# A change to a kernel

A Trainium2 kernel in raw Bass. Each change is traced through the code before it is run; then its result is given, and at the end why.

## The inputs

From the reference program:

~~~python
kernel_name = 'mk_adj_resnorm_d2_adj_r2_1b96e1'
~~~

The reference program's inputs, by name, type and shape:

~~~text
x: float32 [16, 512, 256]
adj: float32 [16, 512, 512]
nodemask: bool [16, 512]
L0_gnn_W_qkv: float32 [256, 1536]
L0_gnn_W_out: float32 [512, 256]
L0_gnn_b_out: float32 [256]
L1_gnn_Wv: float32 [256, 256]
L1_gnn_bv: float32 [256]
L1_gnn_aw: float32 [512, 1]
L1_gnn_ab: float32 [1]
L1_gnn_Wk: float32 [3, 256, 256]
L1_gnn_bk: float32 [3, 256]
~~~

## The kernel

This version passes the check below. Parts that the changes do not touch are left out, as marked.

~~~python
from contextlib import ExitStack
import concourse.bass as bass
from concourse import mybir
P = 128
F32 = mybir.dt.float32
F32R = mybir.dt.float32r
BF16 = mybir.dt.bfloat16
U8 = mybir.dt.uint8
ALU = mybir.AluOpType
ACT = mybir.ActivationFunctionType
HEADS = 8
DH = 64
GAIN = 0.33
SCORE_SCALE = DH ** -0.5
SLOPE = 0.2
EPS_NORM = 1e-5
EPS_SUM = 1e-12
MASKED = 1e30
LOWEST = -3.0e38
LAYER0_JOBS = [
    (-3, "x_transpose", 0), (-3, "x_transpose", 1), (-2, "query", 0), (-2, "key", 0),
    (0, "value", 0), (1, "value", 1), (2, "value", 2), (3, "value", 3),
    (5, "query", 1), (6, "key", 1), (13, "query", 2), (14, "key", 2), (21, "query", 3), (22, "key", 3),
    (26, "mixed_value", 0), (27, "mixed_value", 1),
    (28, "adj_transpose", 0), (29, "adj_transpose", 1), (30, "adj_transpose", 2), (31, "adj_transpose", 3),
    (34, "adj_product", 0), (35, "adj_product", 1), (35, "adj_product", 2), (35, "adj_product", 3),
    (37, "out_product", 0), (37, "out_product", 1)]
LAYER1_JOBS = [
    (3, "x1_transpose", 0), (4, "x1_transpose", 1),
    (7, "hop0", 0), (7, "hop0", 1), (8, "hop0", 2), (8, "hop0", 3), (9, "source_score", 0),
    (10, "hop12", 0), (11, "hop12", 1), (12, "hop12", 2), (15, "hop12", 3),
    (17, "diffuse2", 0), (18, "diffuse2", 1), (19, "diffuse2", 2), (20, "diffuse2", 3),
    (23, "diffuse1", 0), (24, "diffuse1", 1), (25, "diffuse1", 2), (25, "diffuse1", 3)]
LAYER0_SIDE = [(30, "edge_split", 0), (31, "edge_split", 1), (32, "edge_split", 2), (33, "edge_split", 3),
               (29, "head_split", 0), (29, "head_split", 1), (33, "head_split", 2), (36, "head_split", 3)]
LAYER1_SIDE = [(0, "moments0", 0), (1, "normalize0", 0),
               (10, "edge_score", 0), (10, "edge_score", 1), (11, "alpha_exp", 0), (11, "alpha_exp", 1),
               (12, "alpha_split", 0), (12, "alpha_split", 1), (12, "edge_score", 2), (12, "edge_score", 3),
               (13, "alpha_exp", 2), (13, "alpha_exp", 3), (14, "alpha_split", 2), (14, "alpha_split", 3),
               (21, "hop1_split", 0), (22, "hop1_split", 1), (27, "moments1", 0), (28, "normalize1", 0)]
SPLITS = ("x_transpose", "query", "key", "value", "mixed_value", "x1_transpose", "hop12",
          "edge_split", "head_split", "alpha_split", "hop1_split")
RING = 3
SLOTS = range(-3, 38)
UNITS_END = 32
class Plan:
    def __init__(self, layer0, layer1, offset):
        jobs = (LAYER0_JOBS if layer0 else []) + (LAYER1_JOBS if layer1 else [])
        side = (LAYER0_SIDE if layer0 else []) + (LAYER1_SIDE if layer1 else [])
        self.jobs = sorted(jobs, key=lambda j: j[0])
        self.layer0, self.layer1 = layer0, layer1
        self.slots = {slot: [j[1:] for j in self.jobs if j[0] == slot] for slot in SLOTS}
        self.side = {slot: [j[1:] for j in side if j[0] == slot] for slot in SLOTS}
        self.order = {j[1:]: n for n, j in enumerate(self.jobs)}
        self.bank = {j[1:]: (n + offset) % RING for n, j in enumerate(self.jobs)}
        self.taken = {slot: [] for slot in SLOTS}
        for slot, *j in self.jobs:
            self.taken[slot + 1 if 0 <= slot < UNITS_END else slot].append(tuple(j))
        split = [j for slot in SLOTS for j in self.side[slot] + self.taken[slot] if j[0] in SPLITS]
        self.split = {j: n for n, j in enumerate(split)}
FULL = Plan(True, True, 0)
FIRST = Plan(True, False, (-len(LAYER0_JOBS)) % RING)
LAST = Plan(False, True, 0)
assert len(FULL.jobs) % RING == 0
class Signal:
    def __init__(self, sem, first, full):
        self.sem, self.first, self.full = sem, first, full
    def total(self, step, count, unit=1):
        if isinstance(step, int):
            return ((0 if step == 0 else self.first + (step - 1) * self.full) + count) * unit
        assert self.first + count > 0, "a wait on a register must be on a value above zero"
        return step * (self.full * unit) + (self.first - self.full + count) * unit
    def wait(self, eng, step, count, unit=1):
        value = self.total(step, count, unit)
        if not isinstance(value, int) or value > 0:
            eng.wait_ge(self.sem, value)
def graph_layers(nc, x, adj, nodemask, w_qkv, w_out, b_out, w_v, b_v, att_w, att_b, w_k, b_k, out):
    B, N, D = x.shape
    NT = N // P
    KT = D // P
    HD = HEADS * DH
    HT = HD // P
    PAIRS = HEADS // 2
    UNITS = HEADS * NT
    HOPS = w_k.shape[0]
    BUFS = 3
    assert UNITS == UNITS_END and NT == 4 and KT == 2 and HT == 4 and HOPS == 3 and N == 512
    ctx = ExitStack()
    with ctx:
        def sb(name, shape, dt=F32):
            return ctx.enter_context(nc.sbuf_tensor(name, shape, dt))
        def sem(name):
            return ctx.enter_context(nc.semaphore(name))
        def every(name, count):
            return Signal(sem(name), count, count)
        def layer1_only(name, count):
            return Signal(sem(name), 0, count)
        x_in = sb("x_in", [P, NT, D])
        adj_in = sb("adj_in", [P, NT, N])
        mask_in = sb("mask_in", [P, N], U8)
        mix = sb("mix", [P, NT, D])
        x_hi, x_lo = sb("x_hi", [P, KT, N], F32R), sb("x_lo", [P, KT, N], F32R)
        q_hi, q_lo = sb("q_hi", [P, 2, N], F32R), sb("q_lo", [P, 2, N], F32R)
        k_hi, k_lo = sb("k_hi", [P, 2, N], F32R), sb("k_lo", [P, 2, N], F32R)
        value = sb("value", [P, NT, HEADS, 2, DH], F32R)
# ... lines 106 to 116 left out
        heads = sb("heads", [P, HT, N])
        adj_t = sb("adj_t", [P, NT, N])
        edge_hi, edge_lo = sb("edge_hi", [P, NT, N], F32R), sb("edge_lo", [P, NT, N], F32R)
        edge = sb("edge", [P, 2, N])
        x1 = sb("x1", [P, NT, D])
        x1_hi, x1_lo = sb("x1_hi", [P, KT, N], F32R), sb("x1_lo", [P, KT, N], F32R)
        y = sb("y", [P, NT, D])
        hop1 = sb("hop1", [P, NT, D])
        hop_hi, hop_lo = sb("hop_hi", [P, NT, D + 2], F32R), sb("hop_lo", [P, NT, D + 2], F32R)
# ... lines 126 to 146 left out
        def flat(t):
            return t[:, :, :].rearrange("p a b -> p (a b)")
# ... lines 149 to 170 left out
        bank = [ctx.enter_context(nc.psum_tensor(f"job_bank{i}", [P, 512], F32)) for i in range(RING)]
        score_bank = [ctx.enter_context(nc.psum_tensor(f"score_bank{i}", [P, 512], F32)) for i in range(2)]
        turned_bank = [ctx.enter_context(nc.psum_tensor(f"turned_bank{i}", [P, 512], F32)) for i in range(2)]
        out_bank = ctx.enter_context(nc.psum_tensor("out_bank", [P, 512], F32))
        def parts(name, index):
            slot = index % 2
            rows2 = slice(2 * index, 2 * index + 2)
            heads_at = (q_hi, q_lo) if slot == 0 else (k_hi, k_lo)
            return {
                "x_transpose": lambda: (x_hi[:, slot, :], x_lo[:, slot, :]),
                "x1_transpose": lambda: (x1_hi[:, slot, :], x1_lo[:, slot, :]),
                "query": lambda: (q_hi[:, slot, :], q_lo[:, slot, :]),
                "key": lambda: (k_hi[:, slot, :], k_lo[:, slot, :]),
                "value": lambda: (value[:, index, :, 0, :], value[:, index, :, 1, :]),
                "hop12": lambda: (hop_hi[:, index, 0:D], hop_lo[:, index, 0:D]),
                "hop1_split": lambda: (hop_hi[:, rows2, 0:D], hop_lo[:, rows2, 0:D]),
                "edge_split": lambda: (edge_hi[:, index, :], edge_lo[:, index, :]),
                "alpha_split": lambda: (edge_hi[:, index, :], edge_lo[:, index, :]),
                "head_split": lambda: tuple(t[:, index // 2, :] for t in heads_at),
            }[name]()
        def whole(plan, name, index):
            if name == "hop1_split":
                return hop1[:, 2 * index:2 * index + 2, :]
            if name in ("edge_split", "alpha_split"):
                return edge[:, index % 2, :]
            if name == "head_split":
                return heads[:, index, :]
            b = bank[plan.bank[name, index]]
            if name == "hop12":
                return b[:, D:2 * D]
            if name == "value":
                return b[:, :].rearrange("p (h d) -> p h d", h=HEADS)
            return b[:, :]
        x_loaded = every("x_loaded", 1)
        adj_loaded = every("adj_loaded", 1)
        mask_loaded = every("mask_loaded", 1)
        mask_read = every("mask_read", 1)
        row_masks_written = every("row_masks_written", 1)
        x_bias_written = every("x_bias_written", 1)
        job_done = Signal(sem("job_done"), len(FIRST.jobs), len(FULL.jobs))
        high_written = Signal(sem("high_written"), len(FIRST.split), len(FULL.split))
        split_written = Signal(sem("split_written"), len(FIRST.split), len(FULL.split))
        scores_done = every("scores_done", UNITS)
        max_written = every("max_written", UNITS)
        exp_bias_written = every("exp_bias_written", UNITS)
# ... lines 216 to 241 left out
        moments1 = layer1_only("moments1", 2 * NT + 1)
# ... lines 243 to 254 left out
        setup_dve = sem("setup_dve")
        setup_pe = sem("setup_pe")
        setup_hi = sem("setup_hi")
        def f32(t):
            return t.bitcast(F32)
        def halves(b):
            return b[:, :].rearrange("p (a d) -> p a d", a=2)
        block = ctx.enter_context(nc.Block())
        @block.sync
        def _(sp):
            for t in range(KT):
                sp.dma_start(wqkv_raw[t], w_qkv[t * P:(t + 1) * P, :]).then_inc(wqkv_loaded, 16)
            sp.dma_start(wout[:, :, :], w_out.rearrange("(t p) d -> p t d", p=P)).then_inc(wout_loaded, 16)
            sp.dma_start(wv_raw, w_v.rearrange("(t p) d -> p t d", p=P)).then_inc(wv_loaded, 16)
            for t in range(KT):
                sp.dma_start(wk_raw[:, t, :, :], w_k[:, t * P:(t + 1) * P, :].rearrange("k p d -> p k d")
                             ).then_inc(wk_loaded, 16)
            sp.dma_start(att_cols, att_w.rearrange("(g p) o -> p g o", p=P), allow_slow_non_contiguous=True
                         ).then_inc(small_loaded, 16)
            sp.dma_start(bv_cols, b_v.rearrange("(g p o) -> p g o", p=P, o=1), allow_slow_non_contiguous=True
                         ).then_inc(small_loaded, 16)
            sp.dma_start(att_b_all, att_b.rearrange("(a o) -> a o", a=1).broadcast_to([P, 1])
                         ).then_inc(small_loaded, 16)
            sp.dma_start(b_out_all[:, :], b_out.rearrange("(a d) -> a d", a=1).broadcast_to([P, D])
                         ).then_inc(small_loaded, 16)
            sp.dma_start(bk_raw, b_k.rearrange("(a k) d -> a k d", a=1).broadcast_to([P, HOPS, D])
                         ).then_inc(small_loaded, 16)
            sp.dma_start(mask_rows_u8, nodemask.rearrange("b (t p) -> (b t) p", p=P)
                         ).then_inc(mask_rows_loaded, 16)
            def loaded_once():
                sp.wait_ge(wqkv_loaded, 16 * KT)
            def load_graph(s, plan):
                loaded_once()
                if not isinstance(s, int) or s > 0:
                    last = plan.order["x_transpose", KT - 1] + 1
                    job_done.wait(sp, s - 1, last)
                    x_bias_written.wait(sp, s - 1, 1)
                rows = x[bass.ds(s, 1)].rearrange("b (t p) d -> p (b t) d", p=P)
                sp.dma_start(x_in[:, :, :], rows).then_inc(x_loaded.sem, 16)
                loaded_once()
                if not isinstance(s, int) or s > 0:
                    mask_read.wait(sp, s - 1, 1)
                else:
                    sp.wait_ge(setup_dve, MASK_ROWS_STEP)
                sp.dma_start(mask_in[:, :], nodemask[bass.ds(s, 1)].broadcast_to([P, N])
                             ).then_inc(mask_loaded.sem, 16)
                loaded_once()
                if not isinstance(s, int) or s > 0:
                    job_done.wait(sp, s - 1, plan.order["adj_transpose", NT - 1] + 1)
                else:
                    sp.wait_ge(setup_dve, SETUP_DVE_STEPS)
                sp.dma_start(adj_in[:, :, :], adj[bass.ds(s, 1)].rearrange("b (t p) n -> p (b t) n", p=P)
                             ).then_inc(adj_loaded.sem, 16)
            def store_graph(s, g):
                loaded_once()
                out_written.wait(sp, s, 1)
                sp.dma_start(out[bass.ds(g, 1)].rearrange("b (t p) d -> p (b t) d", p=P), y[:, :, :]
                             ).then_inc(out_stored.sem, 16)
            sp.sem_inc(out_stored.sem, 16)
            load_graph(0, FIRST)
            load_graph(1, FIRST)
            with sp.Fori(2, B) as s:
                load_graph(s, FULL)
                store_graph(s - 1, s - 2)
            store_graph(B - 1, B - 2)
            store_graph(B, B - 1)
            out_stored.wait(sp, B, 1, 16)
        @block.tensor
        def _(pe):
            def split_product(dst, pairs, first=True):
                for n, (a_hi, a_lo, b_hi, b_lo) in enumerate(pairs):
                    nc.tensor.matmul(dst, a_hi, b_hi, start=(n == 0), stop=False)
                    nc.tensor.matmul(dst, a_hi, b_lo, start=False, stop=False)
                    last = nc.tensor.matmul(dst, a_lo, b_hi, start=False, stop=(n == len(pairs) - 1))
                return last
# ... lines 330 to 360 left out
            def bank_read(plan, name, index):
                if name in SPLITS:
                    return split_written, plan.split[name, index] + 1
                return {"adj_transpose": edge_exp_written, "adj_product": adj_part_written,
                        "out_product": mix_written, "hop0": hop0_written, "source_score": edge_score_written,
                        "diffuse2": hop1_written, "diffuse1": hops_summed
                        }[name], NT if name == "source_score" else index + 1
            def begin(plan, s, name, index):
                n = plan.order[name, index] - RING
                if n >= 0:
                    signal, count = bank_read(plan, *plan.jobs[n][1:])
                    signal.wait(pe, s, count)
                elif not isinstance(s, int) or s > 0:
                    signal, count = bank_read(FULL, *LAYER0_JOBS[n][1:])
                    signal.wait(pe, s - 1, count)
                return bank[plan.bank[name, index]]
            def split_ready(plan, s, name, index):
                split_written.wait(pe, s, plan.split[name, index] + 1)
            def tile(index):
                return slice(index * P, (index + 1) * P)
            def job(plan, s, name, index):
                done = job_done.sem
                b = begin(plan, s, name, index)
                if name in ("x_transpose", "x1_transpose", "adj_transpose"):
                    if index == 0:
                        if name == "x_transpose":
                            x_loaded.wait(pe, s, 1, 16)
                        elif name == "adj_transpose":
                            adj_loaded.wait(pe, s, 1, 16)
                        else:
                            x1_written.wait(pe, s, NT)
                    src = {"x_transpose": x_in, "x1_transpose": x1, "adj_transpose": adj_in}[name]
                    for t in range(NT):
# ... lines 394 to 398 left out
                    last = split_product(b[:, :], [(wqkv_hi[:, t, kind, tile(index)], wqkv_lo[:, t, kind, tile(index)],
                                                    x_hi[:, t, :], x_lo[:, t, :]) for t in range(KT)])
                elif name == "value":
                    last = split_product(b[:, :], [(x_hi[:, t, tile(index)], x_lo[:, t, tile(index)],
                                                    wqkv_hi[:, t, 2, :], wqkv_lo[:, t, 2, :]) for t in range(KT)])
                elif name == "mixed_value":
                    for half in range(2):
# ... lines 406 to 415 left out
                elif name == "out_product":
                    if index == 0:
                        split_ready(plan, s, "head_split", HT - 1)
                    for half in range(2):
                        rows = tile(2 * index + half)
                        last = split_product(b[:, half * D:(half + 1) * D],
                                             [tuple(part[:, rows] for part in parts("head_split", t))
                                              + (wout_hi[:, t, :], wout_lo[:, t, :]) for t in range(HT)])
                elif name == "hop0":
                    if index == 0:
# ... lines 426 to 446 left out
            def score(s, plan, u):
                h, i = divmod(u, NT)
                pair, rows = h // 2, slice((h % 2) * DH, (h % 2 + 1) * DH)
                if i == 0 and h % 2 == 0:
                    split_ready(plan, s, "key", pair)
                max_written.wait(pe, s, u - 1)
                split_product(score_bank[u % 2][:, :],
                              [(q_hi[rows, pair % 2, tile(i)], q_lo[rows, pair % 2, tile(i)],
                                k_hi[rows, pair % 2, :], k_lo[rows, pair % 2, :])]).then_inc(scores_done.sem, 1)
            def turn(s, u):
                probs_written.wait(pe, s, u + 1)
# ... lines 458 to 461 left out
            def weigh(s, plan, h, half):
                if h == 0 and half == 0:
                    split_ready(plan, s, "value", NT - 1)
                if half == 0:
                    head_written.wait(pe, s, h)
                turned_split.wait(pe, s, NT * h + 2 * half + 2)
                cols = slice(half * 2 * P, (half + 1) * 2 * P)
                for j in range(NT):
                    both = value[:, j, h, :, :].rearrange("p a d -> p (a d)")
                    nc.tensor.matmul(out_bank[:, cols], both, turned_hi[:, j, cols], start=(j == 0), stop=False)
                    last = nc.tensor.matmul(out_bank[:, cols], both, turned_lo[:, j, cols], start=False,
                                            stop=(j == NT - 1))
                last.then_inc(half_done.sem, 1)
            def step(s, plan):
                for slot in SLOTS:
                    if plan.layer0 and 0 <= slot - 2 < UNITS:
                        turn(s, slot - 2)
                    if plan.layer0 and 0 <= slot < UNITS:
                        score(s, plan, slot)
                    for name, index in plan.slots[slot]:
                        job(plan, s, name, index)
                    h, half = divmod(slot - 5, NT)
                    if plan.layer0 and half % 2 == 0 and 0 <= h < HEADS:
                        weigh(s, plan, h, half // 2)
            step(0, FIRST)
            with pe.Fori(1, B) as s:
                step(s, FULL)
            step(B, LAST)
        @block.scalar
        def _(act):
            for t in range(KT):
                act.wait_ge(wqkv_loaded, 16 * KT)
                cols = wqkv_raw[t].rearrange("p (h i d) -> p i h d", h=HEADS, i=3)
                nc.scalar.activation(wvh[:, t, :].rearrange("p (h d) -> p h d", h=HEADS), cols[:, 2], ACT.Copy
# ... lines 496 to 514 left out
            def split(plan, s, name, index):
                if name in plan_banks:
                    job_done.wait(act, s, plan.order[name, index] + 1)
                elif name == "edge_split":
                    edge_written.wait(act, s, index + 1)
                    if index == 0 and plan.layer1:
                        job_done.wait(act, s, plan.order["diffuse1", NT - 1] + 1)
                elif name == "alpha_split":
                    alpha_written.wait(act, s, index + 1)
                elif name == "hop1_split":
                    hop1_written.wait(act, s, 2 * index + 2)
                    job_done.wait(act, s, plan.order["diffuse2", NT - 1] + 1)
                elif name == "head_split":
                    head_written.wait(act, s, 2 * index + 2)
                    scores_done.wait(act, s, UNITS - 2 * NT if index < 2 else UNITS)
                if name == "mixed_value":
                    b = bank[plan.bank[name, index]]
                    for half in range(2):
                        t = 2 * index + half
                        last = nc.scalar.activation(mixed_hi[:, t, :], b[:, half * D:(half + 1) * D], ACT.Identity,
                                                    scale=row_mask[:, t:t + 1])
                    last.then_inc(high_written.sem, 1)
                    return
                if name == "hop12":
                    nc.scalar.activation(hop1[:, index, :], bank[plan.bank[name, index]][:, 0:D], ACT.Copy)
                high, _ = parts(name, index)
                nc.scalar.activation(high, whole(plan, name, index), ACT.Copy).then_inc(high_written.sem, 1)
            plan_banks = {name for _, name, _ in LAYER0_JOBS + LAYER1_JOBS}
            def job(plan, s, name, index):
                if name in SPLITS:
                    split(plan, s, name, index)
                elif name == "adj_transpose":
                    b = bank[plan.bank[name, index]]
                    job_done.wait(act, s, plan.order[name, index] + 1)
                    nc.scalar.activation(adj_t[:, index, :], b[:, :], ACT.Copy)
                    if index >= 2:
                        split_written.wait(act, s, plan.split["edge_split", index - 2] + 1)
                    nc.scalar.activation(edge[:, index % 2, :], b[:, :], ACT.Exp, scale=-1.0
                                         ).then_inc(edge_exp_written.sem, 1)
                elif name == "edge_score":
                    job_done.wait(act, s, plan.order["source_score", 0] + 1)
                    hop0_written.wait(act, s, NT)
                    if index >= 2:
                        split_written.wait(act, s, plan.split["alpha_split", index - 2] + 1)
                    nc.scalar.activation(edge[:, index % 2, :], bank[plan.bank["source_score", 0]][:, :], ACT.Identity,
                                         bias=target_score[:, index:index + 1]).then_inc(edge_score_written.sem, 1)
                elif name == "alpha_exp":
                    leaky_written.wait(act, s, index + 1)
                    nc.scalar.activation(edge[:, index % 2, :], edge[:, index % 2, :], ACT.Exp
                                         ).then_inc(alpha_exp_written.sem, 1)
            def exponent(s, u):
                i, half = u % NT, probs[:, u % BUFS, :]
                exp_bias_written.wait(act, s, u + 1)
                nc.scalar.activation(half, half, ACT.Exp, bias=exp_bias[:, u % 2:u % 2 + 1],
                                     scale=row_scale[:, i:i + 1], accum_out=row_sum[:, i:i + 1]
                                     ).then_inc(exp_written.sem, 1)
            def turned(ap_of, u):
                return ap_of[:, :, (u % NT) * P:(u % NT + 1) * P]
            def split_turned(s, u):
                probs_turned.wait(act, s, u + 1)
                half_done.wait(act, s, u // 2 - 1)
                nc.scalar.activation(turned(turned_hi, u), turned_bank[u % 2][:, :].rearrange("p (j i) -> p j i", j=NT),
                                     ACT.Copy).then_inc(turned_high.sem, 1)
            def take_head(s, h):
                rows = slice((h % 2) * DH, (h % 2 + 1) * DH)
                half_done.wait(act, s, 2 * h + 2)
                nc.scalar.activation(heads[rows, h // 2, :], out_bank[DH:2 * DH, :], ACT.Copy
                                     ).then_inc(head_low_copied.sem, 1)
            def step(s, plan):
                for slot in SLOTS:
                    if plan.layer0 and slot % NT == 0 and 0 <= slot // NT - 2 < HEADS:
                        take_head(s, slot // NT - 2)
                    for name, index in plan.side[slot] + plan.taken[slot]:
                        job(plan, s, name, index)
                    if plan.layer0 and 0 <= slot - 2 < UNITS:
                        split_turned(s, slot - 2)
                    if plan.layer0 and 0 <= slot < UNITS:
                        exponent(s, slot)
            step(0, FIRST)
            with act.Fori(1, B) as s:
                step(s, FULL)
            step(B, LAST)
        @block.vector
        def _(dve):
            setup = [0]
            def link(instruction):
                setup[0] += 1
                instruction.then_inc(setup_dve, 1)
                dve.wait_ge(setup_dve, setup[0])
# ... lines 604 to 689 left out
            def invert_sum(s, u):
                i = u % NT
                exp_written.wait(dve, s, u + 1)
                nc.vector.reciprocal(row_inv[:, i:i + 1], row_sum[:, i:i + 1]).then_inc(inv_written.sem, 1)
            def split_turned(s, u):
                cols = slice((u % NT) * P, (u % NT + 1) * P)
                turned_high.wait(dve, s, u + 1)
                nc.vector.tensor_tensor(turned_lo[:, :, cols], turned_bank[u % 2][:, :].rearrange("p (j i) -> p j i", j=NT),
                                        f32(turned_hi[:, :, cols]), ALU.subtract).then_inc(turned_split.sem, 1)
            def take_head(s, h):
                rows = slice((h % 2) * DH, (h % 2 + 1) * DH)
                head_low_copied.wait(dve, s, h + 1)
                nc.vector.tensor_tensor(heads[rows, h // 2, :], out_bank[0:DH, :], heads[rows, h // 2, :], ALU.add
                                        ).then_inc(head_written.sem, 1)
# ... lines 704 to 713 left out
            def split(plan, s, name, index):
                high_written.wait(dve, s, plan.split[name, index] + 1)
                if name == "mixed_value":
                    b = bank[plan.bank[name, index]]
                    for half in range(2):
                        t = 2 * index + half
                        last = nc.vector.scalar_tensor_tensor(
                            out=mixed_lo[:, t, :], in0=b[:, half * D:(half + 1) * D], scalar=row_mask[:, t:t + 1],
                            in1=f32(mixed_hi[:, t, :]), op0=ALU.mult, op1=ALU.subtract)
                    last.then_inc(split_written.sem, 1)
                    return
                high, low = parts(name, index)
                nc.vector.tensor_tensor(low, whole(plan, name, index), f32(high), ALU.subtract
                                        ).then_inc(split_written.sem, 1)
# ... lines 728 to 731 left out
            def job(plan, s, name, index):
# ... lines 733 to 745 left out
                                                       rstd1[:, t:t + 1], ALU.subtract, ALU.mult)
                    last.then_inc(out_written.sem, 1)
                elif name == "edge_score":
                    half = edge[:, index % 2, :]
                    edge_score_written.wait(dve, s, index + 1)
                    nc.vector.scalar_tensor_tensor(out=half, in0=half, scalar=SLOPE, in1=half,
                                                   op0=ALU.mult, op1=ALU.max).then_inc(leaky_written.sem, 1)
                elif name == "adj_product":
                    job_done.wait(dve, s, plan.order[name, index] + 1)
                    x_bias_written.wait(dve, s, 1)
                    nc.vector.scalar_tensor_tensor(
# ... lines 757 to 795 left out
            def step(s, plan):
                if plan.layer0:
                    masks(s)
                for slot in SLOTS:
                    if plan.layer0 and 0 <= slot - 3 < UNITS:
                        split_turned(s, slot - 3)
                    if plan.layer0 and 0 <= slot < UNITS:
                        score_max(s, slot)
                    if plan.layer0 and 0 <= slot - 1 < UNITS:
                        invert_sum(s, slot - 1)
                    if plan.layer0 and slot % NT == 0 and 0 <= slot // NT - 2 < HEADS:
                        take_head(s, slot // NT - 2)
                    for name, index in plan.side[slot] + plan.taken[slot]:
                        job(plan, s, name, index)
            step(0, FIRST)
            with dve.Fori(1, B) as s:
                step(s, FULL)
            step(B, LAST)
        @block.gpsimd
        def _(pool):
            nc.gpsimd.memset(ones, 1.0).then_inc(const_written, 1)
            pool.wait_ge(const_written, 1)
            nc.gpsimd.affine_select(out=ident[:, :], in_=ones, compare_op=ALU.is_equal, fill=0.0, base=0,
                                    pattern=[[-1, P]], channel_multiplier=1).then_inc(ident_written, 1)
            pool.wait_ge(small_loaded, 16 * 5)
            pool.wait_ge(setup_dve, SETUP_DVE_STEPS)
            def reciprocal_root(s, moments, rstd, var, signal):
                moments.wait(pool, s, 2 * NT + 1)
                nc.gpsimd.tensor_tensor(rstd[:, :], var[:, :], neg_half[:, :], ALU.pow).then_inc(signal.sem, 1)
            def normalize(s, u):
                i = u % NT
                inv_written.wait(pool, s, u + 1)
                nc.gpsimd.tensor_tensor(probs[:, u % BUFS, :], probs[:, u % BUFS, :],
                                        row_inv[:, i:i + 1].broadcast_to([P, N]), ALU.mult
                                        ).then_inc(probs_written.sem, 1)
            def add_bias(s, plan, t):
                if t == 0:
                    x_loaded.wait(pool, s, 1, 16)
                    if plan.layer1:
                        x1_written.wait(pool, s, NT)
                last = nc.gpsimd.tensor_tensor(mix[:, t, :], x_in[:, t, :], b_out_all[:, :], ALU.add)
                if t == NT - 1:
                    last.then_inc(x_bias_written.sem, 1)
            def step(s, plan):
                for slot in SLOTS:
                    if plan.layer0 and 0 <= slot - 1 < UNITS:
                        normalize(s, slot - 1)
                    if plan.layer0 and 5 <= slot < 5 + NT:
                        add_bias(s, plan, slot - 5)
                    for name, index in plan.side[slot] + plan.taken[slot]:
                        half = edge[:, index % 2, :]
                        if name == "moments0":
                            reciprocal_root(s, moments0, rstd0, var0, rstd0_written)
                        elif name == "moments1":
                            reciprocal_root(s, moments1, rstd1, var1, rstd1_written)
                        elif name == "alpha_exp":
                            alpha_exp_written.wait(pool, s, index + 1)
                            nc.gpsimd.tensor_tensor(half, half, adj_t[:, index, :], ALU.mult
                                                    ).then_inc(alpha_written.sem, 1)
                        elif name == "adj_transpose":
                            edge_exp_written.wait(pool, s, index + 1)
                            nc.gpsimd.tensor_tensor(half, half, adj_t[:, index, :], ALU.add
                                                    ).then_inc(edge_written.sem, 1)
            step(0, FIRST)
            with pool.Fori(1, B) as s:
                step(s, FULL)
            step(B, LAST)
MASK_ROWS_STEP = 1
PROJ_READY_STEP = MASK_ROWS_STEP + 4 + 2 + 1 + 1 + 4 + 1
ATT_PROJ_STEP = PROJ_READY_STEP + 1 + 2 + 2 + 2
SETUP_DVE_STEPS = ATT_PROJ_STEP + 6 + 2 + 8 + 4 + 2 + 3
_INS = ['x', 'adj', 'nodemask', 'L0_gnn_W_qkv', 'L0_gnn_W_out', 'L0_gnn_b_out', 'L1_gnn_Wv', 'L1_gnn_bv',
        'L1_gnn_aw', 'L1_gnn_ab', 'L1_gnn_Wk', 'L1_gnn_bk']
def kernel(**inputs):
# ... lines 870 to 875 left out
    for name in _INS:
        a = _np.ascontiguousarray(inputs[name])
        arrays[f"in_{name}_dram"] = a
        args.append(nc.dram_tensor(f"in_{name}_dram", a.shape, _mybir.dt.from_np(a.dtype), kind="ExternalInput").ap())
    shape = inputs["x"].shape
    args.append(nc.dram_tensor("out_0_dram", shape, _mybir.dt.float32, kind="ExternalOutput").ap())
# ... lines 882 to 885 left out
~~~

## The check

Each version is built for the chip and then run in the instruction-level simulator with its race detector on. The run must end, and the outputs must be finite and agree with the reference within bounds. A version can fail by a data race, a semaphore race, a deadlock, NaN or inf, wrong values, a read of memory that it has not written, or a refusal by the build. The simulator fills memory that was never written with NaN and refuses most reads of bytes that still belong to an earlier tile.

## Change 1, to the kernel above

~~~diff
--- before.py
+++ after.py
@@ -17,35 +17,35 @@
 EPS_SUM = 1e-12
 MASKED = 1e30
 LOWEST = -3.0e38
+NEXT_JOBS = [(30, "x_transpose", 0), (31, "x_transpose", 1), (32, "query", 0), (33, "key", 0)]
 LAYER0_JOBS = [
-    (-3, "x_transpose", 0), (-3, "x_transpose", 1), (-2, "query", 0), (-2, "key", 0),
     (0, "value", 0), (1, "value", 1), (2, "value", 2), (3, "value", 3),
-    (5, "query", 1), (6, "key", 1), (13, "query", 2), (14, "key", 2), (21, "query", 3), (22, "key", 3),
-    (26, "mixed_value", 0), (27, "mixed_value", 1),
-    (28, "adj_transpose", 0), (29, "adj_transpose", 1), (30, "adj_transpose", 2), (31, "adj_transpose", 3),
+    (5, "query", 1), (6, "key", 1), (13, "query", 2), (14, "key", 2), (18, "query", 3), (19, "key", 3),
+    (24, "mixed_value", 0), (25, "mixed_value", 1),
+    (27, "adj_transpose", 0), (28, "adj_transpose", 1), (29, "adj_transpose", 2), (30, "adj_transpose", 3),
     (34, "adj_product", 0), (35, "adj_product", 1), (35, "adj_product", 2), (35, "adj_product", 3),
     (37, "out_product", 0), (37, "out_product", 1)]
 LAYER1_JOBS = [
-    (3, "x1_transpose", 0), (4, "x1_transpose", 1),
-    (7, "hop0", 0), (7, "hop0", 1), (8, "hop0", 2), (8, "hop0", 3), (9, "source_score", 0),
-    (10, "hop12", 0), (11, "hop12", 1), (12, "hop12", 2), (15, "hop12", 3),
-    (17, "diffuse2", 0), (18, "diffuse2", 1), (19, "diffuse2", 2), (20, "diffuse2", 3),
-    (23, "diffuse1", 0), (24, "diffuse1", 1), (25, "diffuse1", 2), (25, "diffuse1", 3)]
+    (4, "x1_transpose", 0), (4, "x1_transpose", 1),
+    (7, "hop0", 0), (8, "hop0", 1), (9, "hop0", 2), (10, "hop0", 3), (11, "source_score", 0),
+    (12, "hop12", 0), (15, "hop12", 1), (16, "hop12", 2), (17, "hop12", 3),
+    (20, "diffuse2", 0), (21, "diffuse2", 1), (22, "diffuse2", 2), (23, "diffuse2", 3),
+    (26, "diffuse1", 0), (27, "diffuse1", 1), (28, "diffuse1", 2), (29, "diffuse1", 3)]
 LAYER0_SIDE = [(30, "edge_split", 0), (31, "edge_split", 1), (32, "edge_split", 2), (33, "edge_split", 3),
-               (29, "head_split", 0), (29, "head_split", 1), (33, "head_split", 2), (36, "head_split", 3)]
+               (26, "head_split", 0), (27, "head_split", 1), (33, "head_split", 2), (36, "head_split", 3)]
 LAYER1_SIDE = [(0, "moments0", 0), (1, "normalize0", 0),
-               (10, "edge_score", 0), (10, "edge_score", 1), (11, "alpha_exp", 0), (11, "alpha_exp", 1),
-               (12, "alpha_split", 0), (12, "alpha_split", 1), (12, "edge_score", 2), (12, "edge_score", 3),
-               (13, "alpha_exp", 2), (13, "alpha_exp", 3), (14, "alpha_split", 2), (14, "alpha_split", 3),
-               (21, "hop1_split", 0), (22, "hop1_split", 1), (27, "moments1", 0), (28, "normalize1", 0)]
+               (12, "edge_score", 0), (12, "edge_score", 1), (13, "edge_score", 2), (13, "edge_score", 3),
+               (13, "alpha_exp", 0), (14, "alpha_exp", 1), (15, "alpha_exp", 2), (16, "alpha_exp", 3),
+               (15, "alpha_split", 0), (16, "alpha_split", 1), (17, "alpha_split", 2), (18, "alpha_split", 3),
+               (25, "hop1_split", 0), (25, "hop1_split", 1), (31, "moments1", 0), (32, "normalize1", 0)]
 SPLITS = ("x_transpose", "query", "key", "value", "mixed_value", "x1_transpose", "hop12",
           "edge_split", "head_split", "alpha_split", "hop1_split")
 RING = 3
-SLOTS = range(-3, 38)
+SLOTS = range(38)
 UNITS_END = 32
 class Plan:
-    def __init__(self, layer0, layer1, offset):
-        jobs = (LAYER0_JOBS if layer0 else []) + (LAYER1_JOBS if layer1 else [])
+    def __init__(self, layer0, layer1, following, offset):
+        jobs = (LAYER0_JOBS if layer0 else []) + (LAYER1_JOBS if layer1 else []) + (NEXT_JOBS if following else [])
         side = (LAYER0_SIDE if layer0 else []) + (LAYER1_SIDE if layer1 else [])
         self.jobs = sorted(jobs, key=lambda j: j[0])
         self.layer0, self.layer1 = layer0, layer1
@@ -55,21 +55,30 @@
         self.bank = {j[1:]: (n + offset) % RING for n, j in enumerate(self.jobs)}
         self.taken = {slot: [] for slot in SLOTS}
         for slot, *j in self.jobs:
-            self.taken[slot + 1 if 0 <= slot < UNITS_END else slot].append(tuple(j))
+            self.taken[slot + 1 if slot < UNITS_END else slot].append(tuple(j))
         split = [j for slot in SLOTS for j in self.side[slot] + self.taken[slot] if j[0] in SPLITS]
         self.split = {j: n for n, j in enumerate(split)}
-FULL = Plan(True, True, 0)
-FIRST = Plan(True, False, (-len(LAYER0_JOBS)) % RING)
-LAST = Plan(False, True, 0)
+FULL = Plan(True, True, True, 0)
 assert len(FULL.jobs) % RING == 0
+FIRST = Plan(True, False, True, -len(LAYER0_JOBS + NEXT_JOBS))
+BEFORE = Plan(False, False, True, -len(LAYER0_JOBS + 2 * NEXT_JOBS))
+FINAL = Plan(True, True, False, 0)
+LAST = Plan(False, True, False, len(FINAL.jobs))
+BEFORE.previous, FIRST.previous, FULL.previous, FINAL.previous, LAST.previous = None, BEFORE, FULL, FULL, FINAL
+assert [j[1:] for j in FIRST.jobs[-RING:]] == [j[1:] for j in FULL.jobs[-RING:]]
+assert not any(j[1] in SPLITS for j in FULL.jobs[-RING:])
 class Signal:
-    def __init__(self, sem, first, full):
-        self.sem, self.first, self.full = sem, first, full
+    def __init__(self, sem, before, first, full, last, final):
+        self.sem, self.before, self.first, self.full, self.last, self.final = sem, before, first, full, last, final
     def total(self, step, count, unit=1):
         if isinstance(step, int):
-            return ((0 if step == 0 else self.first + (step - 1) * self.full) + count) * unit
-        assert self.first + count > 0, "a wait on a register must be on a value above zero"
-        return step * (self.full * unit) + (self.first - self.full + count) * unit
+            start = 0 if step < 0 else self.before
+            start += self.first if step > 0 else 0
+            start += (min(step, self.final) - 1) * self.full if step > 1 else 0
+            start += self.last if step > self.final else 0
+            return (start + count) * unit
+        assert self.before + self.first + count > 0, "a wait on a register must be on a value above zero"
+        return step * (self.full * unit) + (self.before + self.first - self.full + count) * unit
     def wait(self, eng, step, count, unit=1):
         value = self.total(step, count, unit)
         if not isinstance(value, int) or value > 0:
@@ -92,9 +101,11 @@
         def sem(name):
             return ctx.enter_context(nc.semaphore(name))
         def every(name, count):
-            return Signal(sem(name), count, count)
+            return Signal(sem(name), 0, count, count, count, B - 1)
         def layer1_only(name, count):
-            return Signal(sem(name), 0, count)
+            return Signal(sem(name), 0, 0, count, count, B - 1)
+        def planned(name, count):
+            return Signal(sem(name), count(BEFORE), count(FIRST), count(FULL), count(FINAL), B - 1)
         x_in = sb("x_in", [P, NT, D])
         adj_in = sb("adj_in", [P, NT, N])
         mask_in = sb("mask_in", [P, N], U8)
@@ -117,7 +128,7 @@
         heads = sb("heads", [P, HT, N])
         adj_t = sb("adj_t", [P, NT, N])
         edge_hi, edge_lo = sb("edge_hi", [P, NT, N], F32R), sb("edge_lo", [P, NT, N], F32R)
-        edge = sb("edge", [P, 2, N])
+        edge = sb("edge", [P, 3, N])
         x1 = sb("x1", [P, NT, D])
         x1_hi, x1_lo = sb("x1_hi", [P, KT, N], F32R), sb("x1_lo", [P, KT, N], F32R)
         y = sb("y", [P, NT, D])
@@ -172,10 +183,13 @@
         score_bank = [ctx.enter_context(nc.psum_tensor(f"score_bank{i}", [P, 512], F32)) for i in range(2)]
         turned_bank = [ctx.enter_context(nc.psum_tensor(f"turned_bank{i}", [P, 512], F32)) for i in range(2)]
         out_bank = ctx.enter_context(nc.psum_tensor("out_bank", [P, 512], F32))
+        def edge_tile(layer, index):
+            if index < 3:
+                return edge[:, index, :]
+            return heads[:, HT - 1, :] if layer == 1 else edge[:, 0, :]
         def parts(name, index):
             slot = index % 2
             rows2 = slice(2 * index, 2 * index + 2)
-            heads_at = (q_hi, q_lo) if slot == 0 else (k_hi, k_lo)
             return {
                 "x_transpose": lambda: (x_hi[:, slot, :], x_lo[:, slot, :]),
                 "x1_transpose": lambda: (x1_hi[:, slot, :], x1_lo[:, slot, :]),
@@ -186,15 +200,21 @@
                 "hop1_split": lambda: (hop_hi[:, rows2, 0:D], hop_lo[:, rows2, 0:D]),
                 "edge_split": lambda: (edge_hi[:, index, :], edge_lo[:, index, :]),
                 "alpha_split": lambda: (edge_hi[:, index, :], edge_lo[:, index, :]),
-                "head_split": lambda: tuple(t[:, index // 2, :] for t in heads_at),
+                "head_split": lambda: (x1_hi[:, slot, :], x1_lo[:, slot, :]) if index < KT else
+                                      (hop_hi[:, 2 * slot:2 * slot + 2, 0:D], hop_lo[:, 2 * slot:2 * slot + 2, 0:D]),
             }[name]()
+        def head_rows(t, i):
+            if t < KT:
+                return x1_hi[:, t, i * P:(i + 1) * P], x1_lo[:, t, i * P:(i + 1) * P]
+            cols = slice((i % 2) * P, (i % 2 + 1) * P)
+            return tuple(part[:, 2 * (t - KT) + i // 2, cols] for part in (hop_hi, hop_lo))
         def whole(plan, name, index):
             if name == "hop1_split":
                 return hop1[:, 2 * index:2 * index + 2, :]
             if name in ("edge_split", "alpha_split"):
-                return edge[:, index % 2, :]
+                return edge_tile(0 if name == "edge_split" else 1, index)
             if name == "head_split":
-                return heads[:, index, :]
+                return heads[:, index, :] if index < KT else heads[:, index, :].rearrange("p (a d) -> p a d", a=2)
             b = bank[plan.bank[name, index]]
             if name == "hop12":
                 return b[:, D:2 * D]
@@ -207,9 +227,9 @@
         mask_read = every("mask_read", 1)
         row_masks_written = every("row_masks_written", 1)
         x_bias_written = every("x_bias_written", 1)
-        job_done = Signal(sem("job_done"), len(FIRST.jobs), len(FULL.jobs))
-        high_written = Signal(sem("high_written"), len(FIRST.split), len(FULL.split))
-        split_written = Signal(sem("split_written"), len(FIRST.split), len(FULL.split))
+        job_done = planned("job_done", lambda plan: len(plan.jobs))
+        high_written = planned("high_written", lambda plan: len(plan.split))
+        split_written = planned("split_written", lambda plan: len(plan.split))
         scores_done = every("scores_done", UNITS)
         max_written = every("max_written", UNITS)
         exp_bias_written = every("exp_bias_written", UNITS)
@@ -286,8 +306,7 @@
             def load_graph(s, plan):
                 loaded_once()
                 if not isinstance(s, int) or s > 0:
-                    last = plan.order["x_transpose", KT - 1] + 1
-                    job_done.wait(sp, s - 1, last)
+                    job_done.wait(sp, s - 1, 0)
                     x_bias_written.wait(sp, s - 1, 1)
                 rows = x[bass.ds(s, 1)].rearrange("b (t p) d -> p (b t) d", p=P)
                 sp.dma_start(x_in[:, :, :], rows).then_inc(x_loaded.sem, 16)
@@ -370,8 +389,8 @@
                 if n >= 0:
                     signal, count = bank_read(plan, *plan.jobs[n][1:])
                     signal.wait(pe, s, count)
-                elif not isinstance(s, int) or s > 0:
-                    signal, count = bank_read(FULL, *LAYER0_JOBS[n][1:])
+                elif plan.previous and -n <= len(plan.previous.jobs):
+                    signal, count = bank_read(plan.previous, *plan.previous.jobs[n][1:])
                     signal.wait(pe, s - 1, count)
                 return bank[plan.bank[name, index]]
             def split_ready(plan, s, name, index):
@@ -384,7 +403,7 @@
                 if name in ("x_transpose", "x1_transpose", "adj_transpose"):
                     if index == 0:
                         if name == "x_transpose":
-                            x_loaded.wait(pe, s, 1, 16)
+                            x_loaded.wait(pe, s + 1, 1, 16)
                         elif name == "adj_transpose":
                             adj_loaded.wait(pe, s, 1, 16)
                         else:
@@ -399,6 +418,8 @@
                     last = split_product(b[:, :], [(wqkv_hi[:, t, kind, tile(index)], wqkv_lo[:, t, kind, tile(index)],
                                                     x_hi[:, t, :], x_lo[:, t, :]) for t in range(KT)])
                 elif name == "value":
+                    if index == 0:
+                        split_written.wait(pe, s, 0)
                     last = split_product(b[:, :], [(x_hi[:, t, tile(index)], x_lo[:, t, tile(index)],
                                                     wqkv_hi[:, t, 2, :], wqkv_lo[:, t, 2, :]) for t in range(KT)])
                 elif name == "mixed_value":
@@ -417,9 +438,8 @@
                     if index == 0:
                         split_ready(plan, s, "head_split", HT - 1)
                     for half in range(2):
-                        rows = tile(2 * index + half)
                         last = split_product(b[:, half * D:(half + 1) * D],
-                                             [tuple(part[:, rows] for part in parts("head_split", t))
+                                             [head_rows(t, 2 * index + half)
                                               + (wout_hi[:, t, :], wout_lo[:, t, :]) for t in range(HT)])
                 elif name == "hop0":
                     if index == 0:
@@ -447,7 +467,9 @@
             def score(s, plan, u):
                 h, i = divmod(u, NT)
                 pair, rows = h // 2, slice((h % 2) * DH, (h % 2 + 1) * DH)
-                if i == 0 and h % 2 == 0:
+                if u == 0:
+                    split_written.wait(pe, s, 0)
+                elif i == 0 and h % 2 == 0:
                     split_ready(plan, s, "key", pair)
                 max_written.wait(pe, s, u - 1)
                 split_product(score_bank[u % 2][:, :],
@@ -483,9 +505,11 @@
                     h, half = divmod(slot - 5, NT)
                     if plan.layer0 and half % 2 == 0 and 0 <= h < HEADS:
                         weigh(s, plan, h, half // 2)
+            step(-1, BEFORE)
             step(0, FIRST)
-            with pe.Fori(1, B) as s:
+            with pe.Fori(1, B - 1) as s:
                 step(s, FULL)
+            step(B - 1, FINAL)
             step(B, LAST)
         @block.scalar
         def _(act):
@@ -526,7 +550,9 @@
                     job_done.wait(act, s, plan.order["diffuse2", NT - 1] + 1)
                 elif name == "head_split":
                     head_written.wait(act, s, 2 * index + 2)
-                    scores_done.wait(act, s, UNITS - 2 * NT if index < 2 else UNITS)
+                    if plan.layer1:
+                        used = ("hop12", NT - 1) if index < KT else ("diffuse1", NT - 1)
+                        job_done.wait(act, s, plan.order[used] + 1)
                 if name == "mixed_value":
                     b = bank[plan.bank[name, index]]
                     for half in range(2):
@@ -539,7 +565,7 @@
                     nc.scalar.activation(hop1[:, index, :], bank[plan.bank[name, index]][:, 0:D], ACT.Copy)
                 high, _ = parts(name, index)
                 nc.scalar.activation(high, whole(plan, name, index), ACT.Copy).then_inc(high_written.sem, 1)
-            plan_banks = {name for _, name, _ in LAYER0_JOBS + LAYER1_JOBS}
+            plan_banks = {name for _, name, _ in FULL.jobs}
             def job(plan, s, name, index):
                 if name in SPLITS:
                     split(plan, s, name, index)
@@ -547,20 +573,22 @@
                     b = bank[plan.bank[name, index]]
                     job_done.wait(act, s, plan.order[name, index] + 1)
                     nc.scalar.activation(adj_t[:, index, :], b[:, :], ACT.Copy)
-                    if index >= 2:
-                        split_written.wait(act, s, plan.split["edge_split", index - 2] + 1)
-                    nc.scalar.activation(edge[:, index % 2, :], b[:, :], ACT.Exp, scale=-1.0
+                    if plan.layer1:
+                        split_written.wait(act, s, plan.split["alpha_split", index] + 1)
+                    if index == 3:
+                        split_written.wait(act, s, plan.split["edge_split", 0] + 1)
+                    nc.scalar.activation(edge_tile(0, index), b[:, :], ACT.Exp, scale=-1.0
                                          ).then_inc(edge_exp_written.sem, 1)
                 elif name == "edge_score":
                     job_done.wait(act, s, plan.order["source_score", 0] + 1)
                     hop0_written.wait(act, s, NT)
-                    if index >= 2:
-                        split_written.wait(act, s, plan.split["alpha_split", index - 2] + 1)
-                    nc.scalar.activation(edge[:, index % 2, :], bank[plan.bank["source_score", 0]][:, :], ACT.Identity,
+                    if index == 0:
+                        split_written.wait(act, s, 0)
+                    nc.scalar.activation(edge_tile(1, index), bank[plan.bank["source_score", 0]][:, :], ACT.Identity,
                                          bias=target_score[:, index:index + 1]).then_inc(edge_score_written.sem, 1)
                 elif name == "alpha_exp":
                     leaky_written.wait(act, s, index + 1)
-                    nc.scalar.activation(edge[:, index % 2, :], edge[:, index % 2, :], ACT.Exp
+                    nc.scalar.activation(edge_tile(1, index), edge_tile(1, index), ACT.Exp
                                          ).then_inc(alpha_exp_written.sem, 1)
             def exponent(s, u):
                 i, half = u % NT, probs[:, u % BUFS, :]
@@ -590,9 +618,11 @@
                         split_turned(s, slot - 2)
                     if plan.layer0 and 0 <= slot < UNITS:
                         exponent(s, slot)
+            step(-1, BEFORE)
             step(0, FIRST)
-            with act.Fori(1, B) as s:
+            with act.Fori(1, B - 1) as s:
                 step(s, FULL)
+            step(B - 1, FINAL)
             step(B, LAST)
         @block.vector
         def _(dve):
@@ -746,7 +776,7 @@
                                                        rstd1[:, t:t + 1], ALU.subtract, ALU.mult)
                     last.then_inc(out_written.sem, 1)
                 elif name == "edge_score":
-                    half = edge[:, index % 2, :]
+                    half = edge_tile(1, index)
                     edge_score_written.wait(dve, s, index + 1)
                     nc.vector.scalar_tensor_tensor(out=half, in0=half, scalar=SLOPE, in1=half,
                                                    op0=ALU.mult, op1=ALU.max).then_inc(leaky_written.sem, 1)
@@ -807,9 +837,11 @@
                         take_head(s, slot // NT - 2)
                     for name, index in plan.side[slot] + plan.taken[slot]:
                         job(plan, s, name, index)
+            step(-1, BEFORE)
             step(0, FIRST)
-            with dve.Fori(1, B) as s:
+            with dve.Fori(1, B - 1) as s:
                 step(s, FULL)
+            step(B - 1, FINAL)
             step(B, LAST)
         @block.gpsimd
         def _(pool):
@@ -843,7 +875,7 @@
                     if plan.layer0 and 5 <= slot < 5 + NT:
                         add_bias(s, plan, slot - 5)
                     for name, index in plan.side[slot] + plan.taken[slot]:
-                        half = edge[:, index % 2, :]
+                        half = edge_tile(0 if name == "adj_transpose" else 1, index)
                         if name == "moments0":
                             reciprocal_root(s, moments0, rstd0, var0, rstd0_written)
                         elif name == "moments1":
@@ -856,9 +888,11 @@
                             edge_exp_written.wait(pool, s, index + 1)
                             nc.gpsimd.tensor_tensor(half, half, adj_t[:, index, :], ALU.add
                                                     ).then_inc(edge_written.sem, 1)
+            step(-1, BEFORE)
             step(0, FIRST)
-            with pool.Fori(1, B) as s:
+            with pool.Fori(1, B - 1) as s:
                 step(s, FULL)
+            step(B - 1, FINAL)
             step(B, LAST)
 MASK_ROWS_STEP = 1
 PROJ_READY_STEP = MASK_ROWS_STEP + 4 + 2 + 1 + 1 + 4 + 1
~~~

### Trace

1. Hunks in order.
- Job tables: `x_transpose` 0/1, `query` 0 and `key` 0 move to `NEXT_JOBS` (slots 30 to 33, for the following graph). Other slots shift. `SLOTS` becomes 0..37.
- Plans: BEFORE, FIRST, FULL, FINAL, LAST, with `previous` and ring offsets.
- `Signal`: five per-step counts. `planned` serves `job_done`, `high_written`, `split_written`.
- `edge`: two to three tiles. `edge_tile` puts layer 1 index 3 in `heads[:, 3]` and layer 0 index 3 in tile 0.
- `head_split`: target moves from q/k to `x1_hi/lo` and `hop_hi/lo`; `head_rows` reads it.
- `load_graph`, `begin`, `x_loaded`, `value`, `score`, `edge_score`, `adj_transpose`: waits change.
- Engine loops: `step(-1, BEFORE)`, `Fori(1, B - 1)`, `step(B - 1, FINAL)`.

2. Ring arithmetic. LAYER0 has 22 jobs, LAYER1 19, NEXT 4. FULL is 45, divisible by 3. BEFORE has offset -30: banks 0,1,2,0. FIRST has offset -26, first bank 1, 26 jobs, ending on bank 2. FULL starts at 0. FINAL has 41 jobs from bank 0 and LAST offset 41. The banks run on without a jump.
The last three jobs of FIRST, FULL and FINAL are `adj_product 3`, `out_product 0`, `out_product 1`. FULL's first trip really follows FIRST, yet waits through `bank_read(FULL, ...)`. Those three use `adj_part_written` and `mix_written`, per-step counts equal in both plans, so the values agree. FIRST's job 0 (bank 1) waits for BEFORE's job 1, also bank 1: right.

3. `Signal.total`. Step -1 starts at 0, step 0 at 4 for `job_done`, step 1 at 30, step 2 at 75. Register form at step 1: 45 + (4 + 26 - 45) = 30, and it agrees. Step B adds (B-2) FULLs and one FINAL: right. For `every`, step B gives B counts, as before. `x_loaded.wait(pe, s + 1, 1, 16)` gives 16 at s=-1, and 16(s+2) on a register, which is graph s+1 loaded.

4. Is `x_in` overwritten early? Graph s is transposed in step s-1. `load_graph(s)` waits `job_done.wait(sp, s - 1, 0)`, all jobs through step s-2, where graph s-1 was transposed, and `x_bias_written` of step s-1. Both readers are covered.
Does this load starve the transpose? Step s at slot 30 needs load s+1, which needs `add_bias` at slots 5..8 of step s and the store of step s-1. Neither depends on slot 30. No cycle.

5. Does the PE block on a bank that its reader cannot reach? DVE calls `score_max(slot)` before its jobs of that slot, so a job in slot t is taken at t+1 only after score t+1. Job n-3 must therefore lie in an earlier slot for slots below 32.
FULL order: values n=0..3 at slots 0..3; x1 transposes 4,5 at slot 4; query1/key1 at 5,6; hop0 8..11 at 7..10; source 12 at 11; hop12_0 13 at 12; query2/key2 14,15 at 13,14; then one per slot up to `diffuse1 0` n=27 at 26. Slots 27..29 each hold one `adj_transpose` and one `diffuse1` (28..33). Slot 30 holds 34 `adj_transpose 3` and 35 `x_transpose 0`. No slot there holds more than two jobs, so n-3 is always earlier.
Source score: job 15 at slot 14 needs four `edge_score_written`; ACT issues them at slots 12 and 13. This holds.

6. The tail. ACT at slot 31 waits for `edge_split 0` low, DVE slot 30, which needs score 30 and ACT's high at slot 30. ACT's `edge_split 0` needs `diffuse1 3`, PE slot 29, which needs `adj_transpose 1`, read by ACT at slot 29. No cycle.
`query 0` at slot 32 needs both x splits. `x_transpose 1` is taken at 32 on ACT and DVE, ahead of `query 0` in the same list. What precedes it there is `split_turned` 29 and `invert_sum` 31 on DVE, `take_head 6` (weigh at slot 31), `edge_split 2` and `normalize1` (pool at 31). None needs PE beyond slot 31. `adj_product 3` at 35 needs `adj_product 0`, taken at 34. `out_product` at 37 needs `head_split 3` at 36, whose last weigh is slot 35. It ends.

7. Edge tiles. `edge_score 0` waits `split_written.wait(act, s, 0)`: every earlier edge and head split, so tiles 0..2 and `heads[:, 3]` are free. `alpha_split 3` is at slot 18. `take_head` first writes `heads[:, 3]` for h=6 at slot 32; ACT's `adj_transpose 3` at slot 31 already waited on `alpha_split 3`. Pool's write to that tile is ordered by `alpha_written` before the split.
Layer 0: each exp waits `alpha_split index`; index 3 reuses tile 0 after `edge_split 0`. In FIRST tiles 0..2 have no earlier layer 1 reader.
`adj_t[:, index]` is copied before that wait. Pool's alpha read of it was awaited by ACT's earlier `alpha_split index`, so the copy is ordered too.

8. `head_split` targets. `x1_hi/lo` are read last by `hop12 3` (slot 17), awaited at slot 26. `hop_hi/lo` are read last by `diffuse1 3`, awaited by splits 2 and 3. DVE's low half follows through `high_written`. The next step rewrites `x1_hi` only after `job_done` of `x1_transpose`, which follows `out_product` on the PE (matmuls complete in order by the Trainium skill's TensorE page). `hop12` likewise.
Indices: t=2, i=3 reads row 1, cols 128..255, element 384 of 512: matches the `p a d` view. Columns D..D+1 are untouched.

9. q/k and x reuse. `query 3` at slot 18 rewrites slot 1, whose pair 1 scores ended at slot 15. `query 0` at 32 rewrites slot 0; pair 2 ended at 23. `x_hi` is rewritten after `x_transpose`'s `job_done`, behind values, queries and `mixed_value`. Who fills q/k for score 0? The previous step; `split_written.wait(pe, s, 0)` covers both halves. `value 0` has the same wait for x.

10. PSUM sharing: ACT reads high, DVE low after `high_written`, PE after `split_written`, so two engines do not meet in one bank.
Space: `edge` grows 2 KiB per partition; the total cannot be formed because allocations are left out. Hidden setup views and the bodies of `moments` and `normalize` are also left out.

11. Forecast: no fault found. The riskiest new access is `heads[:, 3]` as an edge tile; `split_written.wait(act, s, 0)` closes it on one side and the `alpha_split` wait in `adj_transpose` on the other. What remains is memory space and left-out lines.

Verdict before the run: it passes the check (chance of passing: 83 in 100).

### Result

The version passed the check.

## Why change 1 passed

A near version failed with a data race:

~~~text
PsumBankConflict: PSUM bank conflict (core 0): PE WRITE(job_bank0) and the earlier Activation READ(job_bank0) both use PSUM bank 0, partitions 0-31, and nothing orders them: the earlier instruction is Activation instruction #23 and engine PE is only synchronized with Activation instructions through #22.
Prior Instruction I-3101 : ACT Activation wait:S[setup_dve]>=46 out=[dt.float32r@x_hi_set:[[1024, 128], [1, 512]]] in=[dt.float32@job_bank0_set:[[512, 128], [1, 512]], 0, 1, 0] func=ActivationFunctionType.Copy  update:S[high_written]++1
[cut]
~~~

From that version to this one:

~~~diff
--- before.py
+++ after.py
@@ -566,5 +566,5 @@
                 high, _ = parts(name, index)
                 nc.scalar.activation(high, whole(plan, name, index), ACT.Copy).then_inc(high_written.sem, 1)
-            plan_banks = {name for _, name, _ in LAYER0_JOBS + LAYER1_JOBS}
+            plan_banks = {name for _, name, _ in FULL.jobs}
             def job(plan, s, name, index):
                 if name in SPLITS:
~~~

The easiest place to break is the first x split. The change moves `x_transpose` out of `LAYER0_JOBS` into `NEXT_JOBS`. On ACT, `split` waits for the PE's `x_transpose` only under `if name in plan_banks: job_done.wait(...)`, and the other branches do not name `x_transpose`. Here `plan_banks = {name for _, name, _ in FULL.jobs}`, and `FULL` includes `NEXT_JOBS`, so the wait stays. In the original kernel the name stood in `LAYER0_JOBS`.

The near version kept `LAYER0_JOBS + LAYER1_JOBS`. `query` and `key` remained there through their later indices; only `x_transpose` dropped out. Its message shows exactly that. Activation instruction I-3101 is a Copy from `job_bank0` into `x_hi`, with a wait on `setup_dve` and none on `job_done`. `x_transpose 0` of `BEFORE` is in bank 0 (offset -30). The unordered PE write is likely that transpose itself, since `key 0`, the next `BEFORE` job in bank 0, waits on that split; the message does not name the job.

The deciding rule is the checker's, in the message: two engines on one PSUM bank and partitions must be ordered. The PSUM page of the Trainium skill agrees: such accesses must be guarded by semaphore per bank and quadrant. The near version on a chip: not run.

The trace in hindsight. The forecast was right, but the line that the near run tests was never examined: step 1 leaves out the `plan_banks` hunk. Step 9 relies on its effect ("x_hi is rewritten after x_transpose's `job_done`") without quoting it, and step 10 starts at "ACT reads high" without asking what ACT waits for.

False: step 1, "five per-step counts"; `Signal` holds four counts (`before`, `first`, `full`, `last`), and `final` is a step index. The ring, count and slot numbers of steps 2 to 9 recount correctly.

Step 2's equal counts for `adj_part_written` and `mix_written` rest on left-out declarations. The pass settles step 10's doubt about space for the build and, for this simulated run, the left-out bodies.

To carry over. When jobs move from one table to another, check every name set built from the old tables: a name that drops out of a membership test can silently lose the wait behind that test.
